# A change to a kernel

A Trainium2 kernel in raw Bass. Each change is traced through the code before it is run; then its result is given, and at the end why.

## The inputs

From the reference program:

~~~python
kernel_name = 'mk_seq_postln_d1_jaxref_r8_f908d2'
_drawn_inputs = setup_inputs
def setup_inputs(seed: int=0):
    np.random.seed(seed)
    _w = jnp.asarray
    def _L0_attn_setup():
        import jax, jax.numpy as jnp
        import numpy as np
        B, S, H, N, D = (2, 256, 128, 16, 64)
        PAD = -30000.0
        key = jax.random.key(seed)
        kx, kqkv, kout, krpe = jax.random.split(key, 4)
        x = jax.random.normal(kx, (B, S, H), jnp.float32)
        qkv = jax.random.normal(kqkv, (H, 3, N, D), jnp.float32) * H ** (-0.5)
        out_w = jax.random.normal(kout, (N, D, H), jnp.float32) * (N * D) ** (-0.5)
        rpe_bias = jax.random.normal(krpe, (N, S), jnp.float32) * 0.02
        return {'x': x, 'qkv': qkv, 'out_w': out_w, 'rpe_bias': rpe_bias}
    _L0_attn_in = _L0_attn_setup()
    def _L0_ffn_setup():
        import jax, jax.numpy as jnp
        import numpy as np
        DIM = 128
        def _reference_tuple_inner(x, W_r, W_k, W_v, mu_r, mu_k):
            B, T, C = x.shape
            x_prev = jnp.concatenate([jnp.zeros((B, 1, C), x.dtype), x[:, :-1, :]], axis=1)
            xr = mu_r * x + (1.0 - mu_r) * x_prev
            xk = mu_k * x + (1.0 - mu_k) * x_prev
            r = jax.nn.sigmoid(jnp.einsum('btc,dc->btd', xr, W_r))
            k = jnp.einsum('btc,dc->btd', xk, W_k)
            k_act = jnp.square(jax.nn.relu(k))
            out = r * jnp.einsum('btc,dc->btd', k_act, W_v)
            new_state = x[:, -1, :]
            return (out, new_state)
        key = jax.random.key(seed)
        ks = jax.random.split(key, 6)
        B, T, C = (8, 256, DIM)
        x = jax.random.normal(ks[0], (B, T, C), dtype=jnp.float32)
        s = 1.0 / np.sqrt(C)
        W_r = jax.random.uniform(ks[1], (C, C), jnp.float32, -s, s)
        W_k = jax.random.uniform(ks[2], (C, C), jnp.float32, -s, s)
        W_v = jax.random.uniform(ks[3], (C, C), jnp.float32, -s, s)
        mu_r = jax.random.uniform(ks[4], (C,), jnp.float32)
        mu_k = jax.random.uniform(ks[5], (C,), jnp.float32)
        return {'x': x, 'W_r': W_r, 'W_k': W_k, 'W_v': W_v, 'mu_r': mu_r, 'mu_k': mu_k}
    _L0_ffn_in = _L0_ffn_setup()
    _d = {'L0_attn_x': _L0_attn_in['x'], 'L0_attn_qkv': _L0_attn_in['qkv'], 'L0_attn_out_w': _L0_attn_in['out_w'], 'L0_attn_rpe_bias': _L0_attn_in['rpe_bias'], 'L0_ffn_W_r': _L0_ffn_in['W_r'], 'L0_ffn_W_k': _L0_ffn_in['W_k'], 'L0_ffn_W_v': _L0_ffn_in['W_v'], 'L0_ffn_mu_r': _L0_ffn_in['mu_r'], 'L0_ffn_mu_k': _L0_ffn_in['mu_k']}
    _x0 = _d['L0_attn_x']
    _d['L0_attn_x'] = jax.random.normal(jax.random.fold_in(jax.random.key(seed), 1), (4, 1024, 128), dtype=_x0.dtype)
    del _x0
    return _d
def setup_inputs(seed=0):
    import zlib
    import numpy as np
    out = dict(_drawn_inputs(seed))
    spreads = {}
    factors = {'L0_attn_rpe_bias': 6.542, 'L0_ffn_W_r': 3.161, 'L0_ffn_mu_r': 6.247}
    for name, (base, spread) in spreads.items():
        noise = np.random.default_rng([zlib.crc32(name.encode()), seed]).standard_normal(out[name].shape)
        drawn = base * np.exp(spread * noise) if base else spread * noise
        out[name] = jnp.asarray(drawn.astype(out[name].dtype))
    for name, factor in factors.items():
        out[name] = (out[name] * factor).astype(out[name].dtype)
    return out
~~~

## The kernel

This version passes the check below. Parts that the changes do not touch are left out, as marked.

~~~python
import concourse.bass as bass
from concourse import mybir
from contextlib import ExitStack
F32 = mybir.dt.float32
F32R = mybir.dt.float32r
ALU = mybir.AluOpType
ACT = mybir.ActivationFunctionType
BATCH, SEQ, C = 4, 1024, 128
HEADS, D, SPAN = 16, 64, 256
P = 128
PAIRS = HEADS // 2
PAIR_STEPS = BATCH * PAIRS
TILES = SEQ // P
GROUP = 4
NEAR = SPAN + P
FAR = SEQ - NEAR
MASKED = 30000.0
EPS = 1e-5
SCALE = -(D ** -0.5)
ROWS = [(h, i) for g in range(TILES // GROUP) for h in range(2) for i in range(GROUP * g, GROUP * g + GROUP)]
NROWS = len(ROWS)
LEAD = 5
PSLOTS = 8
def bank_list():
    out = []
    for r, (_, i) in enumerate(ROWS):
        for b0 in range(0, i + 1, 4):
            out.append((r, b0, min(4, i + 1 - b0)))
# ... lines 29 to 41 stand in the diff
CH = 13
def build(nc, x, qkv, out_w, rpe, w_r, w_k, w_v, mu_r, mu_k, out):
    seq_d = nc.dram_tensor("bias_by_distance", (HEADS, P, 4 * P), F32, kind="Internal").ap()
    toeplitz = bass.AP(seq_d.tensor, P - 1, [[P * 4 * P, HEADS], [4 * P - 1, P], [1, NEAR]])
    mix_d = nc.dram_tensor("mix_transposed", (PAIR_STEPS, P, SEQ), F32, kind="Internal").ap()
    xt_d = nc.dram_tensor("x_transposed", (BATCH, P, SEQ), F32, kind="Internal").ap()
    x_tiles = x.rearrange("b (t p) c -> p (b t) c", p=P)
# ... lines 49 to 52 left out
    with ExitStack() as ctx:
        def sb(name, shape, dt=F32):
            return ctx.enter_context(nc.sbuf_tensor(name, shape, dt))
        def ps(name, shape):
            return ctx.enter_context(nc.psum_tensor(name, shape, F32))
        def sem(name):
            return ctx.enter_context(nc.semaphore(name))
        ident = sb("ident", [P, P])
        wo = sb("wo", [P, PAIRS, C])
        w_t = sb("w_t", [P, 3, C])
        mu = sb("mu", [P, 4])
        eps = sb("eps", [P, 1])
        x_cur = sb("x_cur", [P, SEQ])
        w_cur = sb("w_cur", [P, 3, P])
        q_hi, q_lo, k_hi, k_lo = (sb(n, [P, SEQ], F32R) for n in ("q_hi", "q_lo", "k_hi", "k_lo"))
        v_new = sb("v_new", [P, 2, TILES, P])
        q_st = [sb(f"q_st{h}", [P, SEQ], F32R) for h in range(2)]
        kh_st = [sb(f"kh_st{h}", [P, SEQ], F32R) for h in range(2)]
        kl_st = [sb(f"kl_st{h}", [P, SEQ], F32R) for h in range(2)]
        v_cur = sb("v_cur", [P, TILES, P])
        table = sb("table", [P, 2, SEQ])
        prob = sb("prob", [P, PSLOTS, SEQ])
        low = sb("low", [P, NROWS])
        total = sb("total", [P, NROWS])
# ... lines 77 to 83 stand in the diff
        o_tile = sb("o_tile", [P, C])
        x1 = sb("x1", [P, C])
        x1_t = sb("x1_t", [P, 1 + SEQ])
        shift = sb("shift", [P, 2, P])
        xr_t = sb("xr_t", [P, P])
        xk_t = sb("xk_t", [P, P])
        gate1, k_act, y2 = xr_t, xk_t, y1
        y3, gate = shift[:, 0, :], shift[:, 1, :]
        stats = sb("stats", [P, 2, 6])
# ... lines 93 to 98 stand in the diff
        upper = pt[1][0][:, 0:2, :]
        w_raw = pt[1][1][:, 0, 0:3 * C].rearrange("p (a c) -> p a c", a=3)
        seq_sb = pt[0][0][0:HEADS, 2, :]
        ps_s = [ps(f"ps_s{k}", [P, SEQ]) for k in range(2)]
        ps_t = [ps(f"ps_t{k}", [P, 4 * P]) for k in range(2)]
        ps_o = ps("ps_o", [P, GROUP * P])
        ps_m = ps("ps_m", [P, 4 * P])
        s_in_x, s_in_w, s_in_rpe, s_in_mu = sem("in_x"), sem("in_w"), sem("in_rpe"), sem("in_mu")
        s_const = sem("const")
        s_zero = sem("zero")
        s_setup_t = sem("setup_transposed")
        s_xt = sem("xt_copied")
        s_wt = sem("wt_copied")
        s_rpe_t = sem("rpe_t")
        s_seq_mm = sem("seq_matmul")
        s_seq = sem("seq_ready")
        s_seq_dram = sem("seq_in_dram")
        s_xt_dram = sem("xt_in_dram")
        s_mu = sem("mu_ready")
        s_load = sem("pair_loaded")
        s_proj = sem("projected")
        s_hi = sem("hi_ready")
        s_lo = sem("lo_ready")
        s_v = sem("v_ready")
        s_stack = [sem(f"stacked{h}") for h in range(2)]
        s_table = [sem(f"table{h}") for h in range(2)]
        s_vcur = sem("v_cur_loaded")
        s_score = sem("scored")
        s_biased = sem("biased")
        s_exp = sem("exped")
        s_inv = sem("inverted")
        s_norm = sem("normalised")
        s_tr = sem("transposed")
        s_ev = [sem("evacuated_dve"), sem("evacuated_act")]
        s_pv = sem("mixed")
        s_o = sem("mix_evacuated")
        s_mix_d = [sem(f"mix_in_dram{g}") for g in range(2)]
        s_xres, s_mixt = sem("x_res_loaded"), sem("mix_tile_loaded")
        s_e1, s_e4, s_e6, s_e8 = sem("out_projected"), sem("x1_transposed"), sem("rk_projected"), sem("v_projected")
        s_chain = sem("tile_chain")
        s_ln = sem("log_var")
        s_rstd = sem("rstd_ready")
        s_x1t = sem("x1_t_ready")
# ... lines 142 to 150 stand in the diff
            before_tiles()
# ... lines 152 to 160 stand in the diff
            return [(n + 1, slot + LEAD - NROWS)] if more else []
        block = ctx.enter_context(nc.Block())
        @block.sync
        def _(sp):
            sp.dma_start(x_in[:, 0:TILES, :], x_tiles[:, 0:TILES, :]).then_inc(s_in_x, 16)
            sp.dma_start(rpe_in, rpe).then_inc(s_in_rpe, 16)
            sp.dma_start(w_cur[:, :, :], qkv_pairs[0, :, :, :]).then_inc(s_load, 16)
            sp.dma_start(x_in[:, TILES:, :], x_tiles[:, TILES:, :]).then_inc(s_in_x, 16)
            for n, w in enumerate((w_r, w_k, w_v)):
                sp.dma_start(w_raw[:, n, :], w).then_inc(s_in_w, 16)
            sp.dma_start(wo[:, :, :], wo_pairs).then_inc(s_in_w, 16)
            for n, m in enumerate((mu_r, mu_k)):
                sp.dma_start(mu[:, n:n + 1], m.rearrange("(c a) -> c a", a=1)).then_inc(s_in_mu, 16)
            sp.wait_ge(s_xt, 1)
            sp.dma_start(x_cur[:, :], x_t[:, 0:SEQ]).then_inc(s_load, 16)
# ... lines 176 to 183 left out
            def stack(h):
                own = slice(D * h, D * h + D)
                for dst, top, bottom in ((q_st[h], q_hi, q_lo), (kh_st[h], k_hi, k_hi), (kl_st[h], k_lo, k_lo)):
                    sp.dma_start(dst[0:D, :].bitcast(F32), top[own, :].bitcast(F32)).then_inc(s_stack[h], 16)
                    sp.dma_start(dst[D:P, :].bitcast(F32), bottom[own, :].bitcast(F32)).then_inc(s_stack[h], 16)
            sp.wait_ge(s_lo, 4)
            stack(0)
            stack(1)
# ... lines 192 to 198 stand in the diff
                sp.wait_ge(s_proj, NPROJ * m)
                lone(sp)
                sp.dma_start(w_cur[:, :, :], qkv_pairs[bass.ds(m % PAIRS, 1), :, :, :]).then_inc(s_load, 16)
                sp.dma_start(x_cur[:, :], xt_d[bass.ds(m // PAIRS % BATCH, 1), :, :]).then_inc(s_load, 16)
            def store_mix(n, g):
                sp.wait_ge(s_o, 2 * n + g + 2)
# ... lines 205 to 216 stand in the diff
                sp.dma_start(mix_tile[:, :, :], tiles[bass.ds(e // TILES, 1), bass.ds(e % TILES, 1), :, :, :])\
                    .then_inc(s_mixt, 16)
            def tile_store(n):
                sp.wait_ge(s_chain, CH * (n - TILE_LAG) + 2 * CH)
                lone(sp)
                sp.dma_start(out_rows[bass.ds((n - TILE_LAG) * P, P), :], o_tile[:, :]).then_inc(s_store, 16)
            def restack(n, h):
                rows = NROWS - GROUP * (1 - h)
                sp.wait_ge(s_score, NROWS * n + rows)
                stack(h)
                sp.wait_ge(s_biased, NROWS * n + rows + 2)
                lone(sp)
                sp.dma_start(table[:, h, FAR:],
# ... lines 230 to 236 stand in the diff
                    sp.dma_start(v_cur[:, :, :], v_new[:, bass.ds(n % 2, 1), :, :]).then_inc(s_vcur, 16)
                if more:
                    sp.wait_ge(s_lo, 4 * n + 8)
                    lone(sp)
                    restack(n, 0)
# ... lines 242 to 260 stand in the diff
            pool.wait_ge(s_const, 1)
            pool.affine_select(out=ident[:, :], in_=ident[:, :], compare_op=ALU.not_equal, fill=1.0, base=0,
                               pattern=[[-1, P]], channel_multiplier=1).then_inc(s_const, 1)
            pool.memset(upper, 1.0).then_inc(s_const, 1)
            pool.wait_ge(s_const, 3)
            pool.affine_select(out=upper, in_=upper, compare_op=ALU.is_gt, fill=0.0, base=-(NEAR - 1),
                               pattern=[[P, 2], [1, 4 * P]], channel_multiplier=1).then_inc(s_const, 1)
            pool.memset(table[:, :, 0:FAR], 0.0).then_inc(s_zero, 1)
            pool.memset(x1_t[:, 0:1], 0.0).then_inc(s_zero, 1)
            pool.memset(eps[:, :], EPS).then_inc(s_zero, 1)
            def normalise(n, r):
                width = P * (ROWS[r][1] + 1)
                pool.wait_ge(s_inv, NROWS * n + r + 1)
                row = prob[:, r % PSLOTS, 0:width]
                nc.gpsimd.tensor_tensor(row, row, inv[:, r:r + 1].broadcast_to([P, width]), ALU.mult)\
                    .then_inc(s_norm, 1)
# ... lines 277 to 282 stand in the diff
            for g in range(BATCH):
                act.wait_ge(s_setup_t, g + 1)
                nc.scalar.activation(x_t[:, SEQ * g:SEQ * g + SEQ], ps_s[g % 2][:, :], ACT.Copy).then_inc(s_xt, 1)
            def project(m, c):
                if c == 0 and not (isinstance(m, int) and m == 0):
                    for h in range(2):
                        act.wait_ge(s_stack[h], 96 * m)
                act.wait_ge(s_proj, NPROJ * m + c + 1)
                if c < 4:
                    dst, scale = (q_hi, SCALE) if c < 2 else (k_hi, 1.0)
                    half = slice(512 * (c % 2), 512 * (c % 2) + 512)
                    nc.scalar.activation(dst[:, half], ps_m[:, :], ACT.Copy, scale=scale).then_inc(s_hi, 1)
                else:
# ... lines 296 to 299 left out
                    nc.scalar.activation(v_new[:, bass.ds(m % 2, 1), half, :], ps_m[:, :].rearrange("p (a t d) -> p a t d", a=1, d=P),
                                         ACT.Copy).then_inc(s_v, 1)
            def exps(n, r):
                width = P * (ROWS[r][1] + 1)
                act.wait_ge(s_biased, NROWS * n + r + 3)
# ... lines 305 to 307 left out
            def evacuate(n, k):
# ... lines 309 to 312 left out
                act.wait_ge(s_tr, NBANKS * (n + 1) + k + 1)
                nc.scalar.activation(pt[h][g][:, b0:b0 + nb, P * (i % GROUP):P * (i % GROUP) + P],
                                     ps_t[1][:, 0:nb * P].rearrange("p (b s) -> p b s", s=P),
                                     ACT.Copy).then_inc(s_ev[1], 1)
            def tile_step(n, slot):
                e = n - TILE_LAG
                for which, at in ((0, LN1_RSTD), (1, LN2_RSTD)):
                    if slot == at:
                        act.wait_ge(s_chain, CH * (e + 1) + (3 if which == 0 else 12))
                        nc.scalar.activation(lnv[:, which:which + 1], mv[:, which, 1:2], ACT.Ln,
                                             bias=eps[:, 0:1]).then_inc(s_ln, 1)
                        act.wait_ge(s_ln, 2 * e + which + 1)
                        nc.scalar.activation(rstd[:, which:which + 1], lnv[:, which:which + 1], ACT.Exp,
                                             scale=-0.5).then_inc(s_rstd, 1)
                if slot == X1_T:
                    act.wait_ge(s_e4, e + 1)
                    lone(act)
                    nc.scalar.activation(x1_t[:, bass.ds(1 + (n - TILE_LAG) % TILES * P, P)], ps_m[:, 0:P], ACT.Copy)\
                        .then_inc(s_x1t, 1)
                if slot == RK_PROJ:
                    act.wait_ge(s_e6, e + 1)
                    nc.scalar.activation(gate, ps_m[:, 0:P], ACT.Exp, scale=-1.0)
                    nc.scalar.activation(k_act[:, :], ps_m[:, P:2 * P], ACT.Relu).then_inc(s_sig, 1)
            for c in range(NPROJ):
                project(0, c)
            act.wait_ge(s_zero, 3)
# ... lines 339 to 346 stand in the diff
                    for row in rows_ahead(n, more, slot):
                        exps(*row)
                    for k in range(1, NBANKS, 2):
                        if BANKS[k][0] == slot:
# ... lines 351 to 360 stand in the diff
            dve.sem_inc(s_ev[0], 1)
            dve.sem_inc(s_ev[1], 1)
            dve.sem_inc(s_o, 1)
            dve.sem_inc(s_chain, CH)
            dve.sem_inc(s_store, 16)
            dve.sem_inc(s_mix_d[0], 16)
            dve.sem_inc(s_mix_d[1], 16)
            dve.wait_ge(s_in_mu, 32)
            nc.vector.tensor_scalar(mu[:, 2:4], mu[:, 0:2], -1.0, 1.0, ALU.mult, ALU.add).then_inc(s_mu, 1)
            nc.vector.memset(seq_sb[:, NEAR:], MASKED).then_inc(s_seq, 1)
            dve.wait_ge(s_rpe_t, 1)
            nc.vector.tensor_copy(rpe_t, ps_t[0][:, 0:2 * HEADS].rearrange("p (a n) -> p a n", a=2)).then_inc(s_rpe_t, 1)
            dve.wait_ge(s_seq_mm, 1)
            nc.vector.tensor_copy(seq_sb[:, 0:NEAR], ps_t[1][0:HEADS, 0:NEAR]).then_inc(s_seq, 1)
            dve.wait_ge(s_wt, 1)
            nc.vector.tensor_copy(w_t[:, :, :], ps_o[:, 0:3 * P].rearrange("p (a n) -> p a n", a=3)).then_inc(s_wt, 1)
            def project(m, c):
                dve.wait_ge(s_hi, 4 * m + c + 1)
                hi, lo, scale = (q_hi, q_lo, SCALE) if c < 2 else (k_hi, k_lo, 1.0)
# ... lines 380 to 383 left out
            def bias(n, r):
# ... lines 385 to 389 left out
                dve.wait_ge(s_tr, NBANKS * (n if before > r else n + 1) + sum(b[0] <= before for b in BANKS))
                dve.wait_ge(s_score, NROWS * n + r + 1)
                lone(dve)
                nc.vector.tensor_tensor_reduce(prob[:, r % PSLOTS, 0:width], ps_s[r % 2][:, 0:width],
                                               table[:, h, SEQ - width:], 1.0, 3.0e38, ALU.add, ALU.min,
                                               low[:, r:r + 1]).then_inc(s_biased, 1)
            def invert(n, r):
                dve.wait_ge(s_exp, NROWS * n + r + 1)
# ... lines 398 to 406 left out
            def store_mix(n, g):
                dve.wait_ge(s_pv, 2 * n + g + 3)
                dve.wait_ge(s_mix_d[g], 16 * n + 16)
                nc.vector.tensor_copy(mix_sb[g][:, :], ps_o[:, :]).then_inc(s_o, 1)
            def tile_step(n, slot):
# ... lines 412 to 422 left out
                if slot == LN1:
                    dve.wait_ge(s_rstd, 2 * e + 1)
                    nc.vector.tensor_scalar(x1[:, :], y1[:, :], mv[:, 0, 0:1], rstd[:, 0:1],
                                            ALU.subtract, ALU.mult).then_inc(s_chain, 1)
                if slot == SHIFT:
                    dve.wait_ge(s_x1t, e + 1)
                    for a, dst in enumerate((xr_t, xk_t)):
                        ins = nc.vector.tensor_scalar(shift[:, a, :], x1_t[:, bass.ds((n - TILE_LAG) % TILES * P, P)],
# ... lines 431 to 433 left out
                    for a, dst in enumerate((xr_t, xk_t)):
                        ins = nc.vector.scalar_tensor_tensor(out=dst[:, :], in0=x1_t[:, bass.ds(1 + (n - TILE_LAG) % TILES * P, P)],
                                                             scalar=mu[:, a:a + 1], in1=shift[:, a, :],
                                                             op0=ALU.mult, op1=ALU.add)
                    ins.then_inc(s_chain, 1)
                if slot == RK_PROJ:
                    dve.wait_ge(s_sig, e + 1)
                    nc.vector.tensor_tensor(k_act[:, :], k_act[:, :], k_act[:, :], ALU.mult)
                    nc.vector.tensor_scalar(gate1[:, :], gate, 1.0, None, ALU.add).then_inc(s_chain, 1)
                if slot == GATE:
                    dve.wait_ge(s_chain, CH * (e + 1) + 7)
                    nc.vector.reciprocal(gate, gate1[:, :]).then_inc(s_chain, 1)
                if slot == V_PROJ:
                    dve.wait_ge(s_e8, e + 1)
                    dve.wait_ge(s_chain, CH * (e + 1) + 8)
                    link(nc.vector.tensor_tensor(y2[:, :], ps_m[:, 0:C], gate, ALU.mult), 9)
                    link(nc.vector.tensor_tensor(y3, y2[:, :], x1[:, :], ALU.add), 10)
                    link(nc.vector.bn_stats(stats[:, 1, :], y3), 11)
                    lone(dve)
                    nc.vector.bn_aggr(mv[:, 1, :], stats[:, 1, :]).then_inc(s_chain, 1)
                if slot == LN2:
                    dve.wait_ge(s_rstd, 2 * e + 2)
                    dve.wait_ge(s_store, 16 * e + 16)
                    nc.vector.tensor_scalar(o_tile[:, :], y3, mv[:, 1, 0:1], rstd[:, 1:2],
                                            ALU.subtract, ALU.mult).then_inc(s_chain, 1)
            for c in range(4):
                project(0, c)
            for r in range(LEAD):
                bias(0, r)
# ... lines 463 to 471 stand in the diff
                    for row in rows_ahead(n, more, slot):
                        bias(*row)
                    for row in rows_ahead(n, more, slot - 1):
                        invert(*row)
                    if prev and slot == MIX_FAR + TILES:
                        store_mix(n - 1, 1)
                    if slot == MIX_NEAR + GROUP:
                        store_mix(n, 0)
                    for k in range(0, NBANKS, 2):
                        if BANKS[k][0] == slot:
# ... lines 482 to 491 stand in the diff
            pe.wait_ge(s_in_rpe, 16)
            for a in range(2):
                ins = nc.tensor.transpose(ps_t[0][:, HEADS * a:HEADS * a + HEADS],
                                          pt[0][0][0:HEADS, 0, P * a:P * a + P], ident[0:HEADS, 0:HEADS])
            ins.then_inc(s_rpe_t, 1)
            for g in range(BATCH):
# ... lines 498 to 500 left out
                for t in range(TILES):
                    ins = nc.tensor.transpose(ps_s[g % 2][:, P * t:P * t + P], x_in[:, TILES * g + t, :], ident[:, :])
                ins.then_inc(s_setup_t, 1)
            pe.wait_ge(s_rpe_t, 2)
            pe.wait_ge(s_const, 4)
            for a in range(2):
                ins = nc.tensor.matmul(ps_t[1][0:HEADS, :], rpe_t[:, a, :], upper[:, a, :], start=(a == 0), stop=(a == 1))
            ins.then_inc(s_seq_mm, 1)
            pe.wait_ge(s_in_w, 64)
            for a in range(3):
                ins = nc.tensor.transpose(ps_o[:, P * a:P * a + P], w_raw[:, a, :], ident[:, :])
            ins.then_inc(s_wt, 1)
# ... lines 513 to 517 left out
            def wait_tile(e, matmuls):
                if matmuls in (0, 1):
                    pe.wait_ge(s_chain, CH * (e + matmuls) + (9 if matmuls == 0 else 1))
# ... lines 521 to 524 left out
                else:
                    pe.wait_ge(s_chain, CH * (e + 1) + 9)
            def project(m, c, tile_too):
# ... lines 528 to 533 left out
                if c < 4:
                    ins = nc.tensor.matmul(ps_m[:, :], w_cur[:, c // 2, :], x_cur[:, 512 * (c % 2):512 * (c % 2) + 512],
                                           start=True, stop=True)
                else:
                    for t in range(4):
                        at = P * (4 * (c - 4) + t)
                        ins = nc.tensor.matmul(ps_m[:, P * t:P * t + P], x_cur[:, at:at + P], w_cur[:, 2, :],
                                               start=True, stop=True)
                ins.then_inc(s_proj, 1)
            def score(n, r):
# ... lines 544 to 547 left out
                for c0 in range(0, P * (i + 1), 512):
                    cols = slice(c0, c0 + max(256, min(512, P * (i + 1) - c0)))
                    for k_st in (kh_st[h], kl_st[h]):
                        ins = nc.tensor.matmul(ps_s[r % 2][:, cols], q_st[h][:, P * i:P * i + P], k_st[:, cols],
                                               start=(k_st is kh_st[h]), stop=(k_st is kl_st[h]))
                ins.then_inc(s_score, 1)
            def transpose(n, r):
                pe.wait_ge(s_norm, NROWS * n + r + 1)
                for k in (k for k in range(NBANKS) if BANKS[k][0] == r):
                    _, b0, nb = BANKS[k]
                    pe.wait_ge(s_ev[k % 2], NBANKS // 2 * n + k // 2 + 1)
                    for b in range(nb):
                        at = P * (b0 + b)
                        ins = nc.tensor.transpose(ps_t[k % 2][:, P * b:P * b + P], prob[:, r % PSLOTS, at:at + P],
                                                  ident[:, :])
                    ins.then_inc(s_tr, 1)
            def mix(n, g, j):
                if j == 0:
                    if g == 0:
                        pe.wait_ge(s_vcur, 16 * n + 16)
                    for which in range(2):
                        pe.wait_ge(s_ev[which], NBANKS // 2 * n + (4 if g == 0 else 12) + 1)
                    pe.wait_ge(s_o, 2 * n + g + 1)
                    lone(pe)
                last = GROUP * (g + 1) - 1
                c0 = P * max(0, j - GROUP * g)
                for h in range(2):
                    ins = nc.tensor.matmul(ps_o[D * h:D * h + D, c0:], v_cur[:, j, D * h:D * h + D],
                                           pt[h][g][:, j, c0:], start=(j == 0), stop=(j == last))
                if j == last:
                    ins.then_inc(s_pv, 1)
            def tile_step(n, slot, more=False):
                e = n - TILE_LAG
                if more and slot in TILE_MATMULS:
                    wait_chunk(n + 1, sum(at <= slot for at in PROJ_SLOTS) - 1)
                if slot in TILE_MATMULS:
                    wait_tile(e, TILE_MATMULS.index(slot))
                if slot == OUT_PROJ:
                    pe.wait_ge(s_mixt, 16 * e + 16)
                    for p in range(PAIRS):
                        ins = nc.tensor.matmul(ps_m[:, 0:C], mix_tile[:, p, :], wo[:, p, :],
                                               start=(p == 0), stop=(p == PAIRS - 1))
                    ins.then_inc(s_e1, 1)
                if slot == X1_T:
                    pe.wait_ge(s_chain, CH * (e + 1) + 4)
                    nc.tensor.transpose(ps_m[:, 0:P], x1[:, :], ident[:, :]).then_inc(s_e4, 1)
                if slot == RK_PROJ:
                    pe.wait_ge(s_chain, CH * (e + 1) + 6)
                    nc.tensor.matmul(ps_m[:, 0:P], xr_t[:, :], w_t[:, 0, :], start=True, stop=True)
                    nc.tensor.matmul(ps_m[:, P:2 * P], w_t[:, 1, :], xk_t[:, :], start=True, stop=True)\
                        .then_inc(s_e6, 1)
                if slot == V_PROJ:
                    pe.wait_ge(s_chain, CH * (e + 1) + 7)
                    nc.tensor.matmul(ps_m[:, 0:C], k_act[:, :], w_t[:, 2, :], start=True, stop=True).then_inc(s_e8, 1)
            pe.sem_inc(s_tr, NBANKS)
            pe.sem_inc(s_pv, 2)
            pe.wait_ge(s_wt, 2)
            for c in range(NPROJ):
                project(0, c, False)
# ... lines 607 to 616 stand in the diff
                    for row in rows_ahead(n, more, slot):
                        score(*row)
                    if tile_too:
                        tile_step(n, slot, more)
                    if prev and 0 <= slot - MIX_FAR < TILES:
                        mix(n - 1, 1, slot - MIX_FAR)
# ... lines 623 to 632 stand in the diff
    import numpy as _np
    import concourse.bacc as _bacc
    from concourse import mybir as _mybir
    from concourse.bass_utils import run_bass_kernel_spmd as _run
    nc = _bacc.Bacc("TRN2", target_bir_lowering=False, num_devices=1)
    arrays, args = {}, []
    for name in _INS:
# ... lines 640 to 647 left out
~~~

## The check

Each version is built for the chip and then run in the instruction-level simulator with its race detector on. The run must end, and the outputs must be finite and agree with the reference within bounds. A version can fail by a data race, a semaphore race, a deadlock, NaN or inf, wrong values, a read of memory that it has not written, or a refusal by the build. The simulator fills memory that was never written with NaN and refuses most reads of bytes that still belong to an earlier tile.

## Change 1, to the kernel above

~~~diff
--- before.py
+++ after.py
@@ -29,13 +29,14 @@
     return out
 BANKS = bank_list()
 NBANKS = len(BANKS)
-PROJ_SLOTS = (1, 2, 3, 5, 6, 8)
+PROJ_SLOTS = (2, 3, 6, 7, 10, 14)
 NPROJ = len(PROJ_SLOTS)
 OUT_PROJ, LN1_RSTD, LN1 = 0, 1, 2
 X1_T, SHIFT = 4, 5
-RK_PROJ, GATE = 7, 8
-V_PROJ, LN2_RSTD, LN2 = 10, 11, 12
+RK_PROJ, GATE = 8, 9
+V_PROJ, LN2_RSTD, LN2 = 12, 13, 14
 TILE_MATMULS = (OUT_PROJ, X1_T, RK_PROJ, V_PROJ)
+WIDE = 4
 MIX_FAR = 0
 MIX_NEAR = 11
 TILE_LAG = PAIRS + 1
@@ -77,7 +78,6 @@
         inv = sb("inv", [P, NROWS])
         pt = [[sb(f"pt{h}{g}", [P, GROUP * (g + 1), GROUP * P]) for g in range(2)] for h in range(2)]
         mix_sb = [sb(f"mix_sb{g}", [P, GROUP * P]) for g in range(2)]
-        x_t = sb("x_t", [P, BATCH * SEQ])
         mix_tile = sb("mix_tile", [P, PAIRS, P])
         x_res = sb("x_res", [P, C])
         y1 = sb("y1", [P, C])
@@ -93,6 +93,15 @@
         mv = sb("mv", [P, 2, 2])
         lnv = sb("lnv", [P, 2])
         rstd = sb("rstd", [P, 2])
+        mix_last = sb("mix_last", [P, PAIRS - 1, SEQ])
+        x_last = x_cur[:, :].rearrange("p (t c) -> p t c", c=C)
+        y1_l, x1_l, shr_l, shk_l, xr_l, xk_l, gate_l, k_l = (prob[:, k, :] for k in range(8))
+        y3_l, o_l = shr_l, shk_l
+        stats_l = sb("stats_last", [P, 2, TILES, 6])
+        mv_l = sb("mv_last", [P, 2, TILES, 2])
+        lnv_l = sb("lnv_last", [P, 2, TILES])
+        rstd_l = sb("rstd_last", [P, 2, TILES])
+        x_t = mix_last[:, 0:BATCH, :].rearrange("p b s -> p (b s)")
         x_in = prob[:, 0:BATCH, :].rearrange("p a (t c) -> p (a t) c", c=C)
         rpe_in = pt[0][0][0:HEADS, 0, 0:SPAN]
         rpe_t = pt[0][0][:, 1, 0:2 * HEADS].rearrange("p (a n) -> p a n", a=2)
@@ -142,9 +151,13 @@
         s_sig = sem("exp_gate")
         s_store = sem("stored")
         s_own = sem("own_instruction")
+        last = {k: sem(f"last_{k}") for k in (
+            "x_loaded", "mix_loaded", "out_projected", "pair_projected", "part1", "y1", "stats1", "mv1", "ln1", "rstd1", "x1",
+            "x1_transposed", "x1_t", "shifted", "xrk", "rk_projected", "exp_gate", "k_squared", "gate1", "gate",
+            "v_projected", "y2", "y3", "stats2", "mv2", "ln2", "rstd2", "out", "stored")}
         def lone(e):
             e.sem_inc(s_own, 1)
-        def drive(e, step, tile, before_tiles=lambda: None):
+        def drive(e, step, before_tiles=lambda: None):
             step(0, prev=False, tile_too=False, more=True)
             with e.Fori(1, TILE_LAG) as n:
                 step(n, prev=True, tile_too=False, more=True)
@@ -152,9 +165,6 @@
             with e.Fori(TILE_LAG, PAIR_STEPS - 1) as n:
                 step(n, prev=True, tile_too=True, more=True)
             step(PAIR_STEPS - 1, prev=True, tile_too=True, more=False)
-            step(PAIR_STEPS, prev=True, tile_too=False, more=None)
-            with e.Fori(PAIR_STEPS, PAIR_STEPS + TILE_LAG) as n:
-                tile(n)
         def rows_ahead(n, more, slot):
             if slot + LEAD < NROWS:
                 return [(n, slot + LEAD)]
@@ -192,7 +202,7 @@
             sp.wait_ge(s_v, 2)
             sp.dma_start(v_cur[:, :, :], v_new[:, 0, :, :]).then_inc(s_vcur, 16)
             sp.wait_ge(s_xt, BATCH)
-            sp.dma_start(xt_d.rearrange("b c s -> c b s"), x_t.rearrange("p (b s) -> p b s", b=BATCH)).then_inc(s_xt_dram, 16)
+            sp.dma_start(xt_d.rearrange("b c s -> c b s"), mix_last[:, 0:BATCH, :]).then_inc(s_xt_dram, 16)
             sp.wait_ge(s_seq_dram, 32)
             sp.wait_ge(s_xt_dram, 16)
             def loads(m):
@@ -205,12 +215,12 @@
                 lone(sp)
                 sp.dma_start(mix_d[bass.ds(n, 1), :, GROUP * P * g:GROUP * P * (g + 1)], mix_sb[g][:, :])\
                     .then_inc(s_mix_d[g], 16)
-            def tile_loads(n, tail=False):
+            def tile_loads(n):
                 sp.wait_ge(s_chain, CH * (n - TILE_LAG) + 1)
                 lone(sp)
                 sp.dma_start(x_res[:, :], x_rows[bass.ds((n - TILE_LAG) * P, P), :]).then_inc(s_xres, 16)
                 for g in range(2):
-                    sp.wait_ge(s_mix_d[g], 16 * PAIR_STEPS + 16 if tail else 16 * n)
+                    sp.wait_ge(s_mix_d[g], 16 * n)
                     lone(sp)
                 tiles = mix_d.rearrange("(b r) d (t s) -> b t d r s", r=PAIRS, s=P)
                 e = n - TILE_LAG
@@ -230,7 +240,7 @@
                              toeplitz[bass.ds((n + 1) % PAIRS * 2 + h, 1), :, :]).then_inc(s_table[h], 16)
             loads(1)
             def step(n, prev, tile_too, more):
-                if prev and more is not None:
+                if prev:
                     sp.wait_ge(s_v, 2 * n + 2)
                     sp.wait_ge(s_pv, 2 * n + 2)
                     lone(sp)
@@ -242,19 +252,33 @@
                 if prev:
                     store_mix(n - 1, 1)
                 if more:
+                    restack(n, 1)
+                if tile_too and more:
+                    tile_loads(n + 1)
+                if more:
                     loads(n + 2)
-                    restack(n, 1)
+                if not more:
+                    sp.wait_ge(s_proj, NPROJ * PAIR_STEPS)
+                    sp.wait_ge(s_load, 32 * (PAIR_STEPS + 1))
+                    sp.dma_start(x_last, x_tiles[:, TILES * (BATCH - 1):, :]).then_inc(last["x_loaded"], 16)
+                    for g in range(2):
+                        sp.wait_ge(s_mix_d[g], 16 * PAIR_STEPS)
+                    sp.dma_start(mix_last[:, :, :], mix_d[PAIR_STEPS - PAIRS:PAIR_STEPS - 1, :, :]
+                                 .rearrange("r d s -> d r s")).then_inc(last["mix_loaded"], 16)
                 if tile_too:
-                    if more:
-                        tile_loads(n + 1)
                     tile_store(n)
-                if more is not None:
+                if more:
                     store_mix(n, 0)
-            def tile(n):
-                tile_loads(n, tail=True)
-                tile_store(n)
-            drive(sp, step, tile, before_tiles=lambda: tile_loads(TILE_LAG))
-            sp.wait_ge(s_store, 16 * BATCH * TILES + 16)
+            drive(sp, step, before_tiles=lambda: tile_loads(TILE_LAG))
+            tile_loads(PAIR_STEPS)
+            tile_store(PAIR_STEPS)
+            for w in range(TILES // WIDE):
+                sp.wait_ge(last["out"], w + 1)
+                sp.dma_start(out.rearrange("b (t p) c -> b p t c", p=P)[BATCH - 1, :, WIDE * w:WIDE * (w + 1), :],
+                             o_l[:, WIDE * P * w:WIDE * P * (w + 1)].rearrange("p (t c) -> p t c", c=C))\
+                    .then_inc(last["stored"], 16)
+            sp.wait_ge(last["stored"], 16 * TILES // WIDE)
+            sp.wait_ge(s_store, 16 * (BATCH - 1) * TILES + 16)
         @block.gpsimd
         def _(pool):
             pool.memset(ident[:, :], 0.0).then_inc(s_const, 1)
@@ -277,6 +301,11 @@
             with pool.Fori(0, PAIR_STEPS) as n:
                 for r in range(NROWS):
                     normalise(n, r)
+            for w in range(TILES // WIDE):
+                cols = slice(WIDE * P * w, WIDE * P * (w + 1))
+                pool.wait_ge(last["exp_gate"], w + 1)
+                nc.gpsimd.tensor_tensor(k_l[:, cols], k_l[:, cols], k_l[:, cols], ALU.mult)\
+                    .then_inc(last["k_squared"], 1)
         @block.scalar
         def _(act):
             nc.scalar.preload_act_table_set("natural_log_exp_and_others")
@@ -339,8 +368,6 @@
             for r in range(LEAD):
                 exps(0, r)
             def step(n, prev, tile_too, more):
-                if more is None:
-                    return
                 for slot in range(NROWS):
                     if more and slot in PROJ_SLOTS:
                         project(n + 1, PROJ_SLOTS.index(slot))
@@ -351,10 +378,31 @@
                             evacuate(n, k)
                     if tile_too:
                         tile_step(n, slot)
-            def tile(n):
-                for slot in range(NROWS):
-                    tile_step(n, slot)
-            drive(act, step, tile)
+            drive(act, step)
+            for slot in range(NROWS):
+                tile_step(PAIR_STEPS, slot)
+            def ln_rstd(which, w):
+                tiles = slice(WIDE * w, WIDE * (w + 1))
+                act.wait_ge(last[f"mv{which + 1}"], w + 1)
+                nc.scalar.activation(lnv_l[:, which, tiles], mv_l[:, which, tiles, 1], ACT.Ln, bias=eps[:, 0:1])\
+                    .then_inc(last[f"ln{which + 1}"], 1)
+                act.wait_ge(last[f"ln{which + 1}"], w + 1)
+                nc.scalar.activation(rstd_l[:, which, tiles], lnv_l[:, which, tiles], ACT.Exp, scale=-0.5)\
+                    .then_inc(last[f"rstd{which + 1}"], 1)
+            groups = [(w, slice(WIDE * P * w, WIDE * P * (w + 1))) for w in range(TILES // WIDE)]
+            for w, cols in groups:
+                ln_rstd(0, w)
+            act.wait_ge(s_chain, CH * ((BATCH - 1) * TILES) + 6)
+            for w, cols in groups:
+                act.wait_ge(last["x1_transposed"], w + 1)
+                nc.scalar.activation(x1_t[:, 1 + cols.start:1 + cols.stop], ps_s[1][:, cols], ACT.Copy)\
+                    .then_inc(last["x1_t"], 1)
+            for w, cols in groups:
+                act.wait_ge(last["rk_projected"], w + 1)
+                nc.scalar.activation(gate_l[:, cols], ps_s[0][:, cols], ACT.Exp, scale=-1.0)
+                nc.scalar.activation(k_l[:, cols], ps_t[w][:, :], ACT.Relu).then_inc(last["exp_gate"], 1)
+            for w, cols in groups:
+                ln_rstd(1, w)
         @block.vector
         def _(dve):
             dve.sem_inc(s_biased, 2)
@@ -463,9 +511,6 @@
                 if r:
                     invert(0, r - 1)
             def step(n, prev, tile_too, more):
-                if more is None:
-                    store_mix(n - 1, 1)
-                    return
                 for slot in range(NROWS):
                     if more and slot in PROJ_SLOTS[:4]:
                         project(n + 1, PROJ_SLOTS.index(slot))
@@ -482,10 +527,74 @@
                             evacuate(n, k)
                     if tile_too:
                         tile_step(n, slot)
-            def tile(n):
-                for slot in range(NROWS):
-                    tile_step(n, slot)
-            drive(dve, step, tile)
+            drive(dve, step)
+            for slot in range(NROWS):
+                if slot == SHIFT:
+                    store_mix(PAIR_STEPS - 1, 1)
+                tile_step(PAIR_STEPS, slot)
+            def each(w):
+                return range(WIDE * w, WIDE * (w + 1))
+            def norm_stats(which, w, y):
+                for t in each(w):
+                    ins = nc.vector.bn_stats(stats_l[:, which, t, :], y[:, P * t:P * t + P])
+                ins.then_inc(last[f"stats{which + 1}"], 1)
+                dve.wait_ge(last[f"stats{which + 1}"], w + 1)
+                lone(dve)
+                for t in each(w):
+                    ins = nc.vector.bn_aggr(mv_l[:, which, t, :], stats_l[:, which, t, :])
+                ins.then_inc(last[f"mv{which + 1}"], 1)
+            def normed(which, w, y, dst, done):
+                dve.wait_ge(last[f"rstd{which + 1}"], w + 1)
+                for t in each(w):
+                    ins = nc.vector.tensor_scalar(dst[:, P * t:P * t + P], y[:, P * t:P * t + P],
+                                                  mv_l[:, which, t, 0:1], rstd_l[:, which, t:t + 1],
+                                                  ALU.subtract, ALU.mult)
+                ins.then_inc(done, 1)
+            groups = [(w, slice(WIDE * P * w, WIDE * P * (w + 1))) for w in range(TILES // WIDE)]
+            dve.wait_ge(s_tr, NBANKS * (PAIR_STEPS + 1))
+            dve.wait_ge(last["x_loaded"], 16)
+            for w, cols in groups:
+                dve.wait_ge(last["out_projected"], w + 1)
+                nc.vector.tensor_tensor(y1_l[:, cols], ps_s[0][:, cols], x_cur[:, cols], ALU.add)\
+                    .then_inc(last["part1"], 1)
+            for w, cols in groups:
+                dve.wait_ge(last["pair_projected"], w + 1)
+                dve.wait_ge(last["part1"], w + 1)
+                nc.vector.tensor_tensor(y1_l[:, cols], ps_s[1][:, cols], y1_l[:, cols], ALU.add)\
+                    .then_inc(last["y1"], 1)
+                dve.wait_ge(last["y1"], w + 1)
+                norm_stats(0, w, y1_l)
+            for w, cols in groups:
+                normed(0, w, y1_l, x1_l, last["x1"])
+            for w, cols in groups:
+                dve.wait_ge(last["x1_t"], w + 1)
+                for a, dst in enumerate((shr_l, shk_l)):
+                    ins = nc.vector.tensor_scalar(dst[:, cols], x1_t[:, cols], mu[:, 2 + a:3 + a], None, ALU.mult)
+                ins.then_inc(last["shifted"], 1)
+                dve.wait_ge(last["shifted"], w + 1)
+                for a, (dst, shifted) in enumerate(((xr_l, shr_l), (xk_l, shk_l))):
+                    ins = nc.vector.scalar_tensor_tensor(out=dst[:, cols], in0=x1_t[:, 1 + cols.start:1 + cols.stop],
+                                                         scalar=mu[:, a:a + 1], in1=shifted[:, cols],
+                                                         op0=ALU.mult, op1=ALU.add)
+                ins.then_inc(last["xrk"], 1)
+            for w, cols in groups:
+                dve.wait_ge(last["exp_gate"], w + 1)
+                nc.vector.tensor_scalar(gate_l[:, cols], gate_l[:, cols], 1.0, None, ALU.add)\
+                    .then_inc(last["gate1"], 1)
+                dve.wait_ge(last["gate1"], w + 1)
+                nc.vector.reciprocal(gate_l[:, cols], gate_l[:, cols]).then_inc(last["gate"], 1)
+            for w, cols in groups:
+                dve.wait_ge(last["v_projected"], w + 1)
+                dve.wait_ge(last["gate"], w + 1)
+                nc.vector.tensor_tensor(y1_l[:, cols], ps_s[1][:, cols], gate_l[:, cols], ALU.mult)\
+                    .then_inc(last["y2"], 1)
+                dve.wait_ge(last["y2"], w + 1)
+                nc.vector.tensor_tensor(y3_l[:, cols], y1_l[:, cols], x1_l[:, cols], ALU.add)\
+                    .then_inc(last["y3"], 1)
+                dve.wait_ge(last["y3"], w + 1)
+                norm_stats(1, w, y3_l)
+            for w, cols in groups:
+                normed(1, w, y3_l, o_l, last["out"])
         @block.tensor
         def _(pe):
             pe.wait_ge(s_const, 2)
@@ -607,10 +716,6 @@
             for r in range(LEAD):
                 score(0, r)
             def step(n, prev, tile_too, more):
-                if more is None:
-                    for j in range(TILES):
-                        mix(n - 1, 1, j)
-                    return
                 for slot in range(NROWS):
                     if more and slot in PROJ_SLOTS:
                         project(n + 1, PROJ_SLOTS.index(slot), tile_too)
@@ -623,10 +728,50 @@
                     if 0 <= slot - MIX_NEAR < GROUP:
                         mix(n, 0, slot - MIX_NEAR)
                     transpose(n, slot)
-            def tile(n):
-                for slot in range(NROWS):
-                    tile_step(n, slot)
-            drive(pe, step, tile)
+            drive(pe, step)
+            def out_project(w):
+                for t in range(WIDE * w, WIDE * (w + 1)):
+                    for p in range(PAIRS - 1):
+                        ins = nc.tensor.matmul(ps_s[0][:, P * t:P * t + P], mix_last[:, p, P * t:P * t + P],
+                                               wo[:, p, :], start=(p == 0), stop=(p == PAIRS - 2))
+                ins.then_inc(last["out_projected"], 1)
+            groups = [(w, slice(WIDE * P * w, WIDE * P * (w + 1))) for w in range(TILES // WIDE)]
+            tile_step(PAIR_STEPS, OUT_PROJ)
+            for j in range(TILES):
+                mix(PAIR_STEPS - 1, 1, j)
+            tile_step(PAIR_STEPS, X1_T)
+            pe.wait_ge(last["mix_loaded"], 16)
+            pe.wait_ge(s_biased, NROWS * PAIR_STEPS + 2)
+            out_project(0)
+            tile_step(PAIR_STEPS, RK_PROJ)
+            out_project(1)
+            tile_step(PAIR_STEPS, V_PROJ)
+            for w, cols in groups:
+                pe.wait_ge(s_o, 2 * (PAIR_STEPS - 1) + w + 2)
+                for t in range(WIDE):
+                    ins = nc.tensor.matmul(ps_s[1][:, cols.start + P * t:cols.start + P * t + P],
+                                           mix_sb[w][:, P * t:P * t + P], wo[:, PAIRS - 1, :], start=True, stop=True)
+                ins.then_inc(last["pair_projected"], 1)
+            for w, cols in groups:
+                pe.wait_ge(last["x1"], w + 1)
+                for t in range(WIDE * w, WIDE * (w + 1)):
+                    ins = nc.tensor.transpose(ps_s[1][:, P * t:P * t + P], x1_l[:, P * t:P * t + P], ident[:, :])
+                ins.then_inc(last["x1_transposed"], 1)
+            for which in range(2):
+                pe.wait_ge(s_ev[which], NBANKS // 2 * PAIR_STEPS + 1)
+            for w, cols in groups:
+                pe.wait_ge(last["xrk"], w + 1)
+                for t in range(WIDE * w, WIDE * (w + 1)):
+                    nc.tensor.matmul(ps_s[0][:, P * t:P * t + P], xr_l[:, P * t:P * t + P], w_t[:, 0, :],
+                                     start=True, stop=True)
+                nc.tensor.matmul(ps_t[w][:, :], w_t[:, 1, :], xk_l[:, cols], start=True, stop=True)\
+                    .then_inc(last["rk_projected"], 1)
+            for w, cols in groups:
+                pe.wait_ge(last["k_squared"], w + 1)
+                for t in range(WIDE * w, WIDE * (w + 1)):
+                    ins = nc.tensor.matmul(ps_s[1][:, P * t:P * t + P], k_l[:, P * t:P * t + P], w_t[:, 2, :],
+                                           start=True, stop=True)
+                ins.then_inc(last["v_projected"], 1)
 _INS = ['L0_attn_x', 'L0_attn_qkv', 'L0_attn_out_w', 'L0_attn_rpe_bias', 'L0_ffn_W_r', 'L0_ffn_W_k', 'L0_ffn_W_v',
         'L0_ffn_mu_r', 'L0_ffn_mu_k']
 def kernel(**inputs):
~~~

### Trace

1. Hunks in order.
- Constants: `PROJ_SLOTS` becomes (2,3,6,7,10,14); `RK_PROJ, GATE` 8, 9; `V_PROJ, LN2_RSTD, LN2` 12, 13, 14; `WIDE = 4`.
- SBUF: `x_t` stops being a buffer and becomes a view of the new `mix_last` [P,7,1024]; eight views of `prob`; small `*_l` tensors; `x_last` is a view of `x_cur`.
- 29 semaphores in `last`; `drive` loses its tile tail.
- sync: `restack(n, 1)` and `tile_loads` go before `loads(n + 2)`; step 31 loads `x_last` and `mix_last`; `store_mix(31, 0)` and `(31, 1)` to DRAM go; new output DMAs.
- gpsimd squares `k_l`. scalar, vector and tensor get one unrolled tile (n=32, e=23), then two groups of four tiles for the last batch, in `ps_s`, `ps_t`, `prob`.

2. Space. In bytes per partition: constants and weights 6164, `x_cur`+`w_cur` 5632, q/k hi/lo 16384, `v_new` 8192, stacks 24576, `v_cur` 4096, `table` 8192, `prob` 32768, row scalars 192, `pt` 49152, `mix_sb` and `mix_tile` 8192, tile buffers about 8276, totalling about 171816. `mix_last` adds 28672 and the small ones 640: about 201128. The Trainium skill's SBUF page gives about 208 KiB usable, 212992. It fits with over 11 KiB left. PSUM is unchanged at 8 banks, and about 80 semaphores are below the 256 on the core, of which some are reserved.

3. Which tiles are handled? The loop and the separate step 31 cover n=9..31, so e=0..22; the unrolled n=32 gives e=23. That is 24 tiles, three batches; the wide part takes batch 3. Final `s_store`: 16 + 24·16 = 400, and the wait is 16·3·8+16 = 400. Agrees.

4. Shared bank `ps_m` under the new slots. Tile matmuls sit at 0, 4, 8, 12, projections at 2, 3, 6, 7, 10, 14; none coincide. The chunk index in `wait_chunk(n + 1, sum(at <= slot ...) - 1)` becomes -1, 1, 3, 4, matching the last projection before each tile matmul. Projection 5 now has four tile matmuls before it; the printed `else` of `wait_tile` is `CH * (e + 1) + 9`, the reading of `V_PROJ`. The lines of `project` that select its argument are left out.

5. Step 31 has `more=False`, so no `wait_chunk`. Formerly `V_PROJ` was the last writer of `ps_m` in step 30; now projection (31,5) at slot 14 is. `OUT_PROJ` at slot 0 of step 31 waits only `s_chain` for the earlier `V_PROJ`. Can it overwrite before ScalarE has read the chunk? BANKS has 24 entries; row 15 holds k=22, 23. Transposing k=23 at slot 15 waits `s_ev[1]` ≥ 12·30+11+1 = 372: the initial 1, 360 from earlier steps and 11 odd banks of step 30, so k=21 is included. ScalarE evacuates k=21 at slot 14, after `project(n + 1, 5)` in the same slot. The skill says ScalarE's queue is strict FIFO, and this order, read then later increment, carries to PE before slot 0. Closed by `pe.wait_ge(s_ev[k % 2], NBANKS // 2 * n + k // 2 + 1)`.

6. Deadlock in the steady loop, n=20. Sync: `v_cur` waits `s_pv` 42 (PE slot 7); `s_lo` 88 (slot 7); `restack(20,0)` needs 12 rows (slot 6), needed at PE slot 11. `store_mix(19,1)` needs DVE slot 8. `restack(20,1)` needs row 15 (slot 10), needed at slot 15. `tile_loads(21)` needs chain value CH·12+1 (slot 0) and `s_mix_d` 16·21, the stores through 19, already issued. `loads(22)` needs `s_proj` 132, slot 14. `tile_store` needs DVE slot 14. Each demand lies before its use. Tile chain: ScalarE `X1_T` 4 before DVE 5; PE 8 after chain 6; ScalarE 8, DVE 8, 9; PE 12; DVE 12; ScalarE 13; DVE 14. No cycle. n=0 has no tile and `loads(1)` precedes it.

7. Sync step 31. `loads` ran for m=1..32 and the first pair makes 33 pairs, so `s_load` is 33·32 = 1056, exactly the wait. So the stray batch-0 load has landed before `x_last` overwrites `x_cur`; `s_proj` 192 says PE is done with it. `s_mix_d[g]`: 16+31·16 = 512 after stores 0..30; waits 512. `mix_last` reads steps 24..30. Its earlier contents as `x_t` were read by the first `x_cur` load (in `s_load`) and by the `xt_d` store (`s_xt_dram`). Closed.

8. Does removing stores for step 31 starve anyone? DVE `store_mix(31, 0)` and `(31, 1)` wait `s_mix_d` 512, met. `tile_loads(32)` waits 512 and reads batch 2. Nothing reads `mix_d[31]`; PE reads `mix_sb` after `s_o` 64 and 65, whose final value is 1+64 = 65.

9. The n=32 tile. PE: `OUT_PROJ`, then mix(31,1) (`s_o` 64, from DVE slot 15), then `X1_T`. DVE does `LN1` first, then `store_mix(31, 1)` at slot 5 (`s_pv` 66), then SHIFT, which needs PE's `X1_T`. PE and DVE orders agree. PE's wait on `mix_loaded` depends on sync before `tile_store(31)`, so nothing circular.

10. Reuse of `ps_s` and `prob`. `s_biased` 512+2 = 514 frees `ps_s`. `s_tr` 24·33 = 792 frees `prob` before DVE writes `y1_l`; ScalarE's `gate_l`, `k_l` come after `xrk`, behind that same wait. 512 columns are one bank, so `w` selects the bank: PE on group 1 never shares a bank with a reader of group 0. `x1_transposed` into `ps_s[1]` follows `last["x1"]`, and DVE finishes both `y1` groups first. RK into `ps_s[0]` follows `xrk`; V into `ps_s[1]` follows `k_squared`, after both ScalarE copies. `ps_t[w]` is freed by `s_ev` 385. `start=True` per 128-column sum clears only bits of finished neighbours.

11. `x1_t`. The old tile's reads end at chain CH·24+6, which ScalarE awaits. Group 0 writes columns 1..512; shift reads 0..511 and 1..512. Group 1 reads 512..1023, column 512 being from group 0. Column 0 is still the zero memset. No overlap with a concurrent write.

12. Arithmetic. Seven pairs plus `wo[:, 7, :]` on `mix_sb`, plus x, gives y1; `xr_l` as stationary gives token rows, `ps_t[w]` gives k transposed; gate = 1/(1+exp(-r)); `y3 = v·gate + x1`. Same formulas. DVE read-after-write pairs are each waited on (`part1`, `y1`, `stats`, `mv` through rstd, `shifted`, `gate1`, `gate`, `y2`, `y3`); ScalarE waits between Ln and Exp.

13. Legality. GpSimd touches only SBUF `k_l`. DVE ops take one PSUM input each. The local name `last` in `mix` is its own scope. `mix_last` DMA has partition first. The final DMAs wait `out` 1, 2 and `stored` 16·8//4 = 32, two DMAs.

14. Weighing: no fault remains. The riskiest new access is `OUT_PROJ` into `ps_m` in step 31, closed by the `s_ev` wait in step 5; next is `x_last` over `x_cur`, closed by the `s_load` total. What stays unseen is inside `project` and `wait_chunk`. The forecast is a pass.

Verdict before the run: it passes the check (chance of passing: 83 in 100).

### Result

The version passed the check.

## Why change 1 passed

A near version failed with a data race:

~~~text
RaceCondition: Single-core race (core 0)
WRITE(x_cur) without proper synchronization with prior op WRITE(x_cur) that updates pair_loaded to 1056, but this WRITE only waited on pair_loaded >= 1024. Both are SDMA packets (numbered per (queue, engine) ring, over the whole run, in the order their producers registered them): prior is packets on HWDGE queue of SP (qSPDynamicHW) engines 0,1,2,3,4,5,6,7,8,9,10,11,12,13,14,15 (#682 on engine 0); current is packets on HWDGE queue of SP (qSPDynamicHW) engines 0,1,2,3,4,5,6,7,8,9,10,11,12,13,14,15 (#687 on engine 0): same ring (engine 0), but no packet from #682 up to (not including) #687 carrie [cut]
[cut]
~~~

From that version to this one (the hunks that bear on the fault; one other is left out):

~~~diff
--- before.py
+++ after.py
@@ -260,4 +260,5 @@
                 if not more:
                     sp.wait_ge(s_proj, NPROJ * PAIR_STEPS)
+                    sp.wait_ge(s_load, 32 * (PAIR_STEPS + 1))
                     sp.dma_start(x_last, x_tiles[:, TILES * (BATCH - 1):, :]).then_inc(last["x_loaded"], 16)
                     for g in range(2):
@@ -556,4 +557,9 @@
                 dve.wait_ge(last["out_projected"], w + 1)
                 nc.vector.tensor_tensor(y1_l[:, cols], ps_s[0][:, cols], x_cur[:, cols], ALU.add)\
+                    .then_inc(last["part1"], 1)
+            for w, cols in groups:
+                dve.wait_ge(last["pair_projected"], w + 1)
+                dve.wait_ge(last["part1"], w + 1)
+                nc.vector.tensor_tensor(y1_l[:, cols], ps_s[1][:, cols], y1_l[:, cols], ALU.add)\
                     .then_inc(last["y1"], 1)
                 dve.wait_ge(last["y1"], w + 1)
@@ -727,6 +733,7 @@
                 for t in range(WIDE * w, WIDE * (w + 1)):
                     for p in range(PAIRS - 1):
-                        nc.tensor.matmul(ps_s[0][:, P * t:P * t + P], mix_last[:, p, P * t:P * t + P], wo[:, p, :],
-                                         start=(p == 0), stop=False)
+                        ins = nc.tensor.matmul(ps_s[0][:, P * t:P * t + P], mix_last[:, p, P * t:P * t + P],
+                                               wo[:, p, :], start=(p == 0), stop=(p == PAIRS - 2))
+                ins.then_inc(last["out_projected"], 1)
             groups = [(w, slice(WIDE * P * w, WIDE * P * (w + 1))) for w in range(TILES // WIDE)]
             tile_step(PAIR_STEPS, OUT_PROJ)
@@ -743,7 +750,7 @@
                 pe.wait_ge(s_o, 2 * (PAIR_STEPS - 1) + w + 2)
                 for t in range(WIDE):
-                    ins = nc.tensor.matmul(ps_s[0][:, cols.start + P * t:cols.start + P * t + P],
-                                           mix_sb[w][:, P * t:P * t + P], wo[:, PAIRS - 1, :], start=False, stop=True)
-                ins.then_inc(last["out_projected"], 1)
+                    ins = nc.tensor.matmul(ps_s[1][:, cols.start + P * t:cols.start + P * t + P],
+                                           mix_sb[w][:, P * t:P * t + P], wo[:, PAIRS - 1, :], start=True, stop=True)
+                ins.then_inc(last["pair_projected"], 1)
             for w, cols in groups:
                 pe.wait_ge(last["x1"], w + 1)
~~~

The easiest place to break was the reuse of `x_cur` in the last step. The steady loop still runs `loads(n + 2)` up to n=30, so a load for m=32, which no projection needs, goes into `x_cur`. With `loads(1)` and the first pair, 33 pairs of DMAs raise `s_load` to 33·32 = 1056. Step 31 then writes `x_last`, a view of `x_cur`. `sp.wait_ge(s_proj, NPROJ * PAIR_STEPS)` shows only that projections through m=31 are done, and these need only 32·32 = 1024.

`sp.wait_ge(s_load, 32 * (PAIR_STEPS + 1))` waits for exactly 1056, so the stray load has landed. The near version lacks that line. Its message names a write of `x_cur` that raises `pair_loaded` to 1056, against a later write that had waited only for 1024. The rule comes from the message and from the Trainium skill's DMA page: one queue does not order two DMAs; the full completion count does.

The two versions also differ in the last pair's projection: it moves from an open accumulation in `ps_s[0]` to a closed one in `ps_s[1]`, added by DVE. In the near form, each later 128-column group's `start=True` clears the bank's bits before the last pair is added, which the PSUM page says loses partial sums on trn2. The printed part of the message does not mention this.

The trace in hindsight. The forecast was right. Step 7 decided it: 33 pairs, 1056, exactly the wait, and the near version's message confirms the 1056. Step 10 closes the PSUM side, since every sum now ends before its neighbour starts. Recounts hold: `s_mix_d` 512, `s_o` 65, `s_tr` 24·33 = 792, `s_ev` 12·32+1 = 385, `s_ev[1]` 372, `s_store` 400.
Step 11 is true as far as it goes, but it leaves out that group 1 also reads columns 513..1024; its order still holds.
Step 4 rested partly on the omitted lines of `project` and `wait_chunk`; the pass settles that doubt for the simulator.

To carry over. When a prefetch loop issues one load more than is consumed and its buffer is then reused for another DMA, count the issued loads and wait for the full total, because the consumers' semaphore does not cover the stray load.
